# A change to a kernel

A Trainium2 kernel in raw Bass. Each change is traced through the code before it is run; then its result is given, and at the end why.

## The inputs

From the reference program:

~~~python
kernel_name = 'mk_xattn_ffn_d2_seqx_r8_df4a0a'
~~~

The reference program's inputs, by name, type and shape:

~~~text
x: float32 [64, 64, 128]
ctx_768: float32 [64, 64, 96]
mask_BxS_bf1: bool [64, 64]
mask_BxS2_bf1: bool [64, 64]
L0_xattn_Wq: float32 [128, 128]
L0_xattn_Wk: float32 [96, 128]
L0_xattn_Wv: float32 [96, 128]
L0_xattn_W_film_in: float32 [128, 256]
L0_xattn_b_film_in: float32 [256]
L0_xattn_W_film_out: float32 [128, 256]
L0_xattn_b_film_out: float32 [256]
L0_xattn_g_norm_in: float32 [128]
L0_xattn_b_norm_in: float32 [128]
L0_xattn_g_norm_out: float32 [128]
L0_xattn_b_norm_out: float32 [128]
L0_xattn_g_ffn: float32 [128]
L0_xattn_b_ffn: float32 [128]
L0_xattn_W1: float32 [128, 512]
L0_xattn_b1: float32 [512]
L0_xattn_W2: float32 [512, 128]
L0_xattn_b2: float32 [128]
L0_xattn_log_dt: float32 [128]
L0_xattn_A_re: float32 [128, 64]
L0_xattn_A_im: float32 [128, 64]
L0_xattn_C_re: float32 [128, 64]
L0_xattn_C_im: float32 [128, 64]
L0_xattn_D_skip: float32 [128]
L0_xattn_mod_gate: float32 []
L0_ffn_rw1: float32 [128, 512]
L0_ffn_rb1: float32 [512]
L0_ffn_rw2: float32 [512, 8]
L0_ffn_rb2: float32 [8]
L0_ffn_ew1: float32 [8, 128, 512]
L0_ffn_eb1: float32 [8, 512]
L0_ffn_ew2: float32 [8, 512, 128]
L0_ffn_eb2: float32 [8, 128]
L1_xattn_Wq: float32 [128, 128]
L1_xattn_bq: float32 [128]
L1_xattn_Wk: float32 [96, 128]
L1_xattn_bk: float32 [128]
L1_xattn_Wv: float32 [96, 128]
L1_xattn_bv: float32 [128]
L1_xattn_Wo: float32 [128, 128]
L1_xattn_bo: float32 [128]
L1_xattn_scale: float32 [1]
L1_ffn_Wg: float32 [8, 128]
L1_ffn_W1: float32 [8, 256, 128]
L1_ffn_b1: float32 [8, 256]
L1_ffn_A1: float32 [8, 16, 128]
L1_ffn_B1: float32 [8, 256, 16]
L1_ffn_W2: float32 [8, 128, 256]
L1_ffn_b2: float32 [8, 128]
L1_ffn_A2: float32 [8, 16, 256]
L1_ffn_B2: float32 [8, 128, 16]
L1_ffn_W3: float32 [8, 256, 128]
L1_ffn_b3: float32 [8, 256]
L1_ffn_A3: float32 [8, 16, 128]
L1_ffn_B3: float32 [8, 256, 16]
~~~

## The kernel

This version passes the check below. Parts that the changes do not touch are left out, as marked.

~~~python
from contextlib import ExitStack
import numpy as np
import concourse.bass as bass
from concourse import mybir
F32 = mybir.dt.float32
U8 = mybir.dt.uint8
I32 = mybir.dt.int32
U32 = mybir.dt.uint32
F32R = mybir.dt.float32r
ALU = mybir.AluOpType
ACT = mybir.ActivationFunctionType
AX = mybir.AxisListType
P = 128
B, T, D = 64, 64, 128
DC = 96
NT = B * T // P
TB = 4
NBLK = NT // TB
H0, DH0 = 4, 32
H1, DH1 = 16, 8
KTOP = 32
NS = 64
HID = 512
NE = 8
# ... lines 25 to 29 left out
TAKEN = -3e38
# ... lines 31 to 40 left out
class Steps:
    def __init__(self, eng, sem):
        self.eng, self.sem, self.n = eng, sem, 0
    def did(self, ins):
        ins.then_inc(self.sem, 1)
        self.n += 1
    def wait(self):
        self.eng.wait_ge(self.sem, self.n)
    def then(self, ins):
        self.did(ins)
        self.wait()
    def passed(self):
        self.eng.sem_inc(self.sem, 1)
        self.n += 1
        self.wait()
    def clear(self):
# ... lines 57 to 62 stand in the diff
        self.own, self.before = [], []
    def sb(self, name, shape, dt=F32, ctx=None):
        return (ctx or self.ctx).enter_context(self.nc.sbuf_tensor(name, shape, dt))
    def ps(self, name, shape, ctx, dt=F32):
        return ctx.enter_context(self.nc.psum_tensor(name, shape, dt))
    def sem(self, name):
        self.own.append(self.nc.alloc_semaphore(name=name))
        return self.own[-1]
    def end_phase(self):
        for h in self.own:
# ... lines 73 to 75 left out
        self.own, self.before = [], self.own
class Tile:
    def __init__(self, t, k, j, fixed):
        self.t, self.k, self.j, self.fixed = t, k, j, fixed
    def by(self, d):
        q = self.j + d
        return Tile(self.t + d, self.k + q // 2, q % 2, self.fixed)
    def real(self):
        return not self.fixed or 0 <= self.t < NT
def sweep(eng, slot, first, lo, hi, last):
    for t in range(first, lo):
        slot(Tile(t, t // 2, t % 2, True))
    with eng.Fori(0, (hi - lo) // 2) as i:
# ... lines 89 to 94 stand in the diff
        eng.wait_ge(sem, n)
def wide(ap, shape):
    return ap.to_broadcast(shape)
def block_statistics(dve, step, src, w):
    for k in range(TB):
        step.did(dve.bn_stats(w["st"][:, k, :], src[:, k, :]))
    step.wait()
# ... lines 102 to 104 left out
def inverse_root(pool, step, w, done):
# ... lines 106 to 115 left out
    m.then_inc(done, 1)
def normalise_block(dve, out, src, w):
    for k in range(TB):
        m = dve.tensor_scalar(out[:, k, :], src[:, k, :], w["mv"][:, k, 0:1], w["rstd"][:, k:k + 1], ALU.subtract, ALU.mult)
    return m
def setup(nc, C, A, G):
    with ExitStack() as ctx:
        vrow = C.sb("vrow", [NVEC, D], ctx=ctx)
        mk8 = C.sb("mk8", [P, NT, T], U8, ctx)
        tm8 = C.sb("tm8", [NT, P], U8, ctx)
# ... lines 126 to 132 stand in the diff
        big = C.sb("big", [P, 8, 2, NS], ctx=ctx)
        ctm = C.sb("ctm", [P, 2, 8, NS], ctx=ctx)
        kpad = C.sb("kpad", [P, P], ctx=ctx)
        st = C.sb("st", [P, NT, 6], ctx=ctx)
        w = {n: C.sb("w_" + n, [P, NT] + k, ctx=ctx) for n, k in (("mv", [2]), ("v", []), ("a", []), ("rstd", []))}
        shift = C.sb("shift", [P, NT], ctx=ctx)
# ... lines 139 to 147 stand in the diff
            def _(sp):
                xv = A["x"].rearrange("(n b) t d -> (b t) n d", b=2)
                for k in range(4):
                    sp.dma_start(G.X[:, 8 * k:8 * k + 8, :], xv[:, 8 * k:8 * k + 8, :]).then_inc(x_loaded[k], 16)
# ... lines 152 to 160 stand in the diff
                    sp.dma_start(mk8[T * b2:T * b2 + T, :, :], src).then_inc(s["masks"], 16)
# ... lines 162 to 168 stand in the diff
                sp.wait_ge(s["kpad"], 1)
                sp.dma_start(G.kd, kpad[:]).then_inc(s["kd"], 16)
                sp.wait_ge(s["kd"], 16)
            @block.gpsimd
            def _(pool):
                pool.memset(G.ident[:], 0.0).then_inc(s["zero"], 1)
                pool.memset(G.triu[:], 1.0).then_inc(s["zero"], 1)
                pool.memset(G.ones[:], 1.0).then_inc(s["zero"], 1)
                pool.memset(G.onesrow[:], 1.0).then_inc(s["zero"], 1)
                pool.wait_ge(s["zero"], 4)
                pool.affine_select(out=G.ident[:], in_=G.ident[:], compare_op=ALU.not_equal, fill=1.0,
                                   base=0, pattern=[[-1, P]], channel_multiplier=1).then_inc(s["ident"], 1)
                pool.affine_select(out=G.triu[:], in_=G.triu[:], compare_op=ALU.is_gt, fill=0.0,
                                   base=0, pattern=[[1, P]], channel_multiplier=-1).then_inc(s["ident"], 1)
                for e in range(NE):
                    pool.memset(G.iota8[:, e:e + 1], float(e - NE)).then_inc(s["ident"], 1)
                pool.memset(kpad[:, 0:T], 0.0).then_inc(s["ident"], 1)
                step = Steps(pool, s["step"])
                pool.wait_ge(s["var"], 1)
                inverse_root(pool, step, w, s["root"])
                pool.wait_ge(s["root"], 1)
                step.then(pool.tensor_tensor(shift[:], w["mv"][:, :, 0], w["rstd"][:], ALU.mult))
                pool.tensor_scalar(shift[:], shift[:], -1.0, None, ALU.mult).then_inc(s["shift"], 1)
                var2 = w2["mv"][:, :, 1]
                step.then(pool.tensor_tensor(var2, w["rstd"][:], w["rstd"][:], ALU.mult))
                step.then(pool.tensor_tensor(var2, var2, w["mv"][:, :, 1], ALU.mult))
                inverse_root(pool, step, w2, s["root"])
                pool.wait_ge(s["masks"], 48)
# ... lines 197 to 209 stand in the diff
                pe.wait_ge(s["vec"], 16 * len(VEC))
# ... lines 211 to 216 stand in the diff
                act.dma_start(kin[:, 1, :], A["L0_xattn_A_im"]).then_inc(s["kin"], 16)
                act.dma_start(kin[:, 2, :], A["L0_xattn_C_re"]).then_inc(s["kin"], 16)
                act.dma_start(kin[:, 3, :], A["L0_xattn_C_im"]).then_inc(s["kin"], 16)
                for name, (at, n) in VEC.items():
                    src = A[name]
                    if len(src.shape) == 1:
                        src = src.rearrange("(c p) -> c p", p=D)
                    else:
                        src = src.rearrange("e (c p) -> (e c) p", p=D)
                    act.dma_start(vrow[at:at + n, :], src).then_inc(s["vec"], 16)
                act.preload_act_table(ACT.Exp)
                act.wait_ge(s["vec_ps"], 1)
                act.activation(G.vec[:], psv[:, 0:NVEC], ACT.Copy).then_inc(s["vec_sb"], 1)
                act.wait_ge(s["vec_sb"], 1)
                at = VEC["L0_xattn_log_dt"][0]
                act.activation(G.dt[:], G.vec[:, at:at + 1], ACT.Exp).then_inc(s["exp"], 1)
                act.wait_ge(s["args"], 1)
                act.activation(kt[:, 3, :], kt[:, 0, :], ACT.Exp).then_inc(s["exp"], 1)
                act.wait_ge(s["args"], 2)
                act.activation(kt[:, 4:6, :], kt[:, 4:6, :], ACT.Sin).then_inc(s["trig"], 1)
                act.wait_ge(s["shift"], 1)
                for t in range(NT):
                    act.activation(G.XT[:, t, :], G.X[:, t, :], ACT.Identity, scale=w["rstd"][:, t:t + 1],
# ... lines 240 to 245 stand in the diff
                for k in range(4):
                    dve.wait_ge(x_loaded[k], 16)
                    for t in range(8 * k, 8 * k + 8):
                        step.did(dve.bn_stats(st[:, t, :], G.X[:, t, :]))
                step.wait()
                for t in range(NT):
                    m = dve.bn_aggr(w["mv"][:, t, :], st[:, t, :])
                m.then_inc(s["var"], 1)
                TT, TS = dve.tensor_tensor, dve.tensor_scalar
                dve.wait_ge(s["kin"], 64)
                dve.wait_ge(s["exp"], 1)
                TS(kt[:, 0, :], kin[:, 0, :], G.dt[:, 0:1], None, ALU.mult).then_inc(s["args"], 1)
# ... lines 258 to 268 left out
                TS(kt[:, 4:6, :], kt[:, 4:6, :], float(np.float32(3.1415925)), float(np.float32(-3.1415925)),
                   ALU.min, ALU.max).then_inc(s["args"], 1)
                dve.wait_ge(s["exp"], 2)
                dve.wait_ge(s["trig"], 1)
# ... lines 273 to 316 left out
                dve.wait_ge(s["ident"], 11)
                for a in range(8):
                    u = wide(zU[:, a:a + 1, :, :], [P, 8, 2, NS])
                    step.then(TT(big[:], zV[:], u, ALU.mult))
                    step.then(dve.tensor_reduce(kpad[:, T + 8 * a:T + 8 * a + 8],
                                                big[:].rearrange("p b c n -> p b (c n)"), AX.X, ALU.add))
                at = VEC["L0_xattn_D_skip"][0]
                TT(kpad[:, T:T + 1], kpad[:, T:T + 1], G.vec[:, at:at + 1], ALU.add).then_inc(s["kpad"], 1)
                dve.wait_ge(s["kpad"], 1)
def first_attention(nc, C, A, G):
    scale = 1.0 / float(np.sqrt(DH0).astype(np.float32))
# ... lines 328 to 354 stand in the diff
                    return ctx_v[bass.ds(t * P, P), :]
                def slot(x):
                    a, c = x.by(3), x.by(-1)
                    if a.real():
                        after(sp, s["turned"], a.t - 1)
                        sp.dma_start(cs[a.j][:], rows(a.t)).then_inc(loaded[a.j], 16)
# ... lines 361 to 375 stand in the diff
                        after(pool, s["attn_turned"], m.t - 1)
                        step.did(pool.tensor_tensor(pr[m.j][:, 0:2, :], pr[m.j][:, 0:2, :], pr[m.j][:, 2:4, :], ALU.add))
                        step.wait()
                        pool.tensor_tensor(at[m.j][:, 0:T], pr[m.j][:, 0, :], pr[m.j][:, 1, :], ALU.add).then_inc(s["attn"], 1)
                    if x.real():
# ... lines 381 to 424 stand in the diff
                        pe.wait_ge(again[j], (vec.k + 1) * 16)
                        pe.matmul(psb[j][0:DC, P:2 * P], cb[j][:], abd[j][:], start=True, stop=True).then_inc(s["u"], 1)
                    if qk.real():
                        j = qk.j
                        pe.wait_ge(s["turned_sb"], qk.t + 1)
                        pe.matmul(psa[j][:, 256:384], G.wq[:], xf[j][:], start=True, stop=True)
                        pe.matmul(psa[j][:, 384:512], G.wk[:], cf[j][:], start=True, stop=True).then_inc(s["qk"], 1)
                    if score.real():
                        j = score.j
                        pe.wait_ge(s["qk_sb"], score.t + 1)
                        after(pe, s["scores_sb"], score.t - 1)
                        for b2 in range(2):
# ... lines 437 to 450 stand in the diff
                copy = lambda out, in_: act.activation(out, in_, ACT.Copy)
                def slot(x):
                    turn, qk, attn, vec, film = (x.by(d) for d in (3, 2, -1, -2, -3))
                    if turn.real():
                        j = turn.j
                        act.wait_ge(s["turned"], turn.t + 1)
                        after(act, s["ctx_kept"], turn.t - 1)
                        copy(xf[j][:], psa[j][:, 0:P])
# ... lines 459 to 465 stand in the diff
                    if qk.real():
                        j = qk.j
                        act.wait_ge(s["qk"], qk.t + 1)
                        after(act, s["scores"], qk.t - 1)
                        copy(qt[j][:], psa[j][:, 256:384])
                        for h in range(H0):
                            rows = slice(DH0 * h, DH0 * h + DH0)
                            m = copy(kb[j][rows, :, h, :], psa[j][rows, 384:512].rearrange("p (b g) -> p b g", b=2))
                        m.then_inc(s["qk_sb"], 1)
                    if film.real():
                        act.wait_ge(s["film"], film.t + 1)
# ... lines 477 to 528 stand in the diff
    with ExitStack() as ctx:
        toe = [C.sb(f"toe{j}", [P, CH, P], ctx=ctx) for j in range(2)]
        psy = [C.ps(f"psy{j}", [P, CH, NT], ctx) for j in range(2)]
        ym = [C.sb(f"ym{j}", [P, NT, CH], ctx=ctx) for j in range(2)]
        yn = [C.sb(f"yn{j}", [P, NT, CH], ctx=ctx) for j in range(2)]
        flip = C.sb("flip", [P, P], ctx=ctx)
        psr = [C.ps(f"psr{j}", [P, TB, D], ctx) for j in range(2)]
        s = {n: C.sem("conv_" + n) for n in ("zero", "flip", "y", "y_film", "y_sum", "step", "rev", "rev_sb")}
        loaded = [C.sem(f"conv_toeplitz_loaded{j}") for j in range(2)]
        with nc.Block() as block:
            @block.sync
            def _(sp):
                sp.wait_ge(s["zero"], 2)
                for g in range(NG):
# ... lines 543 to 545 left out
                    for b2 in range(2):
                        src = bass.AP(G.kd.tensor, g * (CH * P) + 1, [[1, T], [P, CH], [1, T]])
                        sp.dma_start(toe[j][T * b2:T * b2 + T, :, T * b2:T * b2 + T], src).then_inc(loaded[j], 16)
            @block.gpsimd
            def _(pool):
# ... lines 551 to 558 left out
                for j in range(2):
                    pool.memset(toe[j][:], 0.0).then_inc(s["zero"], 1)
                with pool.Fori(0, NG // 2) as i:
                    for j in range(2):
# ... lines 563 to 565 left out
                        pool.tensor_tensor(yn[j][:], ym[j][:], G.FO[:, :, bass.ds(g * CH + D, CH)], ALU.add).then_inc(s["step"], 1)
                        pool.wait_ge(s["step"], g + 1)
                        pool.tensor_tensor(G.XT[:, :, ch], G.XT[:, :, ch], yn[j][:], ALU.add).then_inc(s["y_sum"], 1)
                pool.wait_ge(s["y_sum"], NG + 2)
            @block.tensor
            def _(pe):
                pe.wait_ge(s["flip"], 3)
                with pe.Fori(0, NBLK // 2) as i:
                    for j in range(2):
                        b = i * 2 + j
                        pe.wait_ge(s["rev_sb"], b + 1)
                        pe.matmul(psr[j][:], flip[:], G.XM[:, bass.ds(b * TB, TB), :], start=True, stop=True).then_inc(s["rev"], 1)
# ... lines 578 to 588 left out
            def _(act):
                act.sem_inc(s["rev_sb"], 2)
                act.preload_act_table(ACT.Copy)
                with act.Fori(0, NBLK // 2) as i:
                    for j in range(2):
                        b = i * 2 + j
                        act.wait_ge(s["rev"], b + 1)
                        act.activation(G.XM[:, bass.ds(b * TB, TB), :], psr[j][:], ACT.Copy).then_inc(s["rev_sb"], 1)
            @block.vector
            def _(dve):
                dve.sem_inc(s["y_film"], 2)
                with dve.Fori(0, NG // 2) as i:
                    for j in range(2):
# ... lines 602 to 604 left out
                        dve.tensor_tensor(ym[j][:], psy[j][:].rearrange("p c b -> p b c"),
                                          G.FO[:, :, bass.ds(g * CH, CH)], ALU.mult).then_inc(s["y_film"], 1)
def fold_weights(C, A, G, ctx):
    NC = HE // P
    def two(name, shape):
        return [C.sb(f"fold_{name}{j}", shape, ctx=ctx) for j in range(2)]
# ... lines 611 to 617 left out
    psb = C.ps("fold_psb", [P, 512], ctx)
    psb2 = C.ps("fold_psb2", [P, 512], ctx)
    s = {n: C.sem("fold_" + n) for n in ("bt", "bt_sb", "w", "w_sb")}
    loaded = [C.sem(f"fold_loaded{j}") for j in range(2)]
# ... lines 622 to 662 left out
def turn_rows(nc, C, A, G, tag, gather=False):
    with ExitStack() as ctx:
        def two(name, shape):
            return [C.sb(f"{tag}{name}{j}", shape, ctx=ctx) for j in range(2)]
        xs = two("xs", [P, TB, D])
# ... lines 668 to 770 left out
def first_mlp_and_router(nc, C, A, G, clear, load):
    gv, bv = VEC["L0_xattn_g_ffn"][0], VEC["L0_xattn_b_ffn"][0]
    b1, rb1 = VEC["L0_xattn_b1"][0], VEC["L0_ffn_rb1"][0]
    NH = HID // P
    with ExitStack() as ctx:
        def two(name, shape):
            return [C.sb(f"{name}{j}", shape, ctx=ctx) for j in range(2)]
# ... lines 778 to 780 left out
        xs, xf, xf1 = two("mlp_xs", [P, TB, D]), two("mlp_xf", [D, TB * P]), two("rt_xf", [D, TB * P])
        hs, rs = two("mlp_hs", [P, NH, TB * P]), two("rt_rs", [P, NH, TB * P])
# ... lines 783 to 800 left out
        var, root = ([C.sem(f"mlp_{n}{q}") for q in range(3)] for n in ("var", "root"))
# ... lines 802 to 804 left out
        with nc.Block() as block:
# ... lines 806 to 908 left out
            def _(dve):
                step = Steps(dve, s["dve"])
                dve.wait_ge(s["weights"], 8 * 16)
                for t in range(-2, NBLK + 2):
                    close, last = t - 1, t - 2
# ... lines 914 to 948 left out
                src, k = 0, 1
                while k < NT:
                    dve.tensor_copy(run[1 - src][:, 0:k, :], run[src][:, 0:k, :])
                    step.then(dve.tensor_tensor(run[1 - src][:, k:NT, :], run[src][:, k:NT, :], run[src][:, 0:NT - k, :], ALU.add))
                    src, k = 1 - src, 2 * k
# ... lines 954 to 964 left out
                slot, keep = w["m"][:, 0, :], w["m"][:, 1, :]
# ... lines 966 to 978 left out
def prepare_biases(C, A, tag, name, ctx):
    gs = C.sb(tag + "gs", [P, NBLK, TB, 32], ctx=ctx)
    bd = C.sb(tag + "bd", [P, TB, D], ctx=ctx)
    zero, loaded = C.sem(tag + "zero"), C.sem(tag + "loaded")
    def clear(pool):
        pool.memset(bd[:], 0.0).then_inc(zero, 1)
        pool.memset(gs[:], 0.0).then_inc(zero, 1)
# ... lines 986 to 991 left out
def add_gated_biases(nc, C, G, tag, memory, beside=None):
# ... lines 993 to 1036 left out
def first_experts(nc, C, A, G):
    eb1 = VEC["L0_ffn_eb1"][0]
    S = CAP // P
    with ExitStack() as ctx:
# ... lines 1041 to 1057 left out
        with nc.Block() as block:
# ... lines 1059 to 1076 left out
            def _(pe):
                def turn(e):
# ... lines 1079 to 1117 left out
                    dve.tensor_copy(xt[e % 2][:], pst[:]).then_inc(s["turned_sb"], 1)
# ... lines 1119 to 1121 left out
def second_attention(nc, C, A, G):
    bqi, bki, bvi = (VEC["L1_xattn_" + n][0] for n in ("bq", "bk", "bv"))
    HG = 4
    W = 2 * (DH1 + 1)
    with ExitStack() as ctx:
        def two(name, shape):
            return [C.sb(f"a1_{name}{j}", shape, ctx=ctx) for j in range(2)]
        wq, wk, wv, wo = (C.sb("a1_w" + n, [k, D], ctx=ctx) for n, k in (("q", D), ("k", DC), ("v", DC), ("o", D)))
# ... lines 1130 to 1136 left out
        mx, dd, pp = two("mx", [P, H1]), two("dd", [P, H1, T]), two("pp", [P, H1, T])
# ... lines 1138 to 1140 left out
        pss = [C.ps(f"a1_pss{h}", [P, 2, 512], ctx) for h in range(2)]
# ... lines 1142 to 1146 left out
        with nc.Block() as block:
            SWEEP = (-2, 3, 29, NT + 1)
# ... lines 1149 to 1155 left out
            def _(pool):
# ... lines 1157 to 1171 left out
                pool.sem_inc(s["zero"], 1)
                def slot(x):
                    g = x.by(1)
                    if g.real():
                        after(pool, s["v"], g.t - 1)
                        pool.tensor_copy(c2[g.j][:], G.ctxT[:, bass.ds(g.t * P, P)]).then_inc(s["c2"], 1)
                sweep(pool, slot, *SWEEP)
            @block.tensor
            def _(pe):
                pe.wait_ge(s["weights"], 96)
                def scores(g, half):
# ... lines 1183 to 1194 left out
                def slot(x):
# ... lines 1196 to 1232 left out
            def _(act):
# ... lines 1234 to 1236 left out
                ident = ACT.Identity
                def exp(x, half):
# ... lines 1239 to 1242 left out
                def slot(x):
                    a, g, c = x.by(2), x.by(1), x.by(-1)
                    exp(x, 1)
                    if c.real():
                        act.wait_ge(s["o_turned"], c.t + 1)
                        act.activation(of[c.j][:], pso[:, 384:512], ident, bias=G.vec[:, bvi:bvi + 1]).then_inc(s["of"], 1)
                    if g.real():
                        act.wait_ge(s["v"], g.t + 1)
                    if a.real():
                        act.wait_ge(s["qk"], a.t + 1)
                        act.activation(qt[a.j][:], psx[:, 0:P], ident, scale=sca[:, 0:1], bias=bqs[:, 0:1])
                        k = psx[:, P:2 * P].rearrange("p (b k) -> p b k", b=2)
                        for h in range(HG):
                            m = act.activation(kb[a.j][:, :, h, :], k, ident, scale=m4[:, h:h + 1], bias=bk4[:, h:h + 1])
                        m.then_inc(s["qk_sb"], 1)
                    if g.real():
                        v = psx[:, 2 * P:3 * P].rearrange("p (k c d) -> p k c d", c=2, d=DH1)
                        for b in range(2):
                            for odd in range(2):
                                m = act.activation(vb[g.j][T * odd:T * odd + T, b, :, odd, 0:DH1],
                                                   v[T * b:T * b + T, :, odd, :], ACT.Copy)
                        m.then_inc(s["v_sb"], 1)
                    if x.real():
                        for half in range(2):
                            act.wait_ge(s["turned"], x.t * 2 + half + 1)
                            act.activation(pt[x.j][:, 4 * half:4 * half + 4, :], psp[half][:], ACT.Copy).then_inc(s["turned_sb"], 1)
                    exp(g, 0)
                sweep(act, slot, *SWEEP)
            @block.vector
            def _(dve):
# ... lines 1273 to 1277 left out
                dve.sem_inc(s["ready"], 1)
                step.then(dve.tensor_tensor(G.X[:], G.X[:], wide(bo[:].unsqueeze(1), [P, NT, D]), ALU.add))
                step.clear()
                def centre(g, half):
# ... lines 1282 to 1285 left out
                    src = pss[half][:, :, 0:HG * T].rearrange("p g (h k) -> p g h k", h=HG)
# ... lines 1287 to 1290 left out
                    dve.tensor_tensor(out, src, wide(m.unsqueeze(3), [P, 2, HG, T]), ALU.subtract).then_inc(s["scores_sb"], 1)
                def slot(x):
                    g, c = x.by(1), x.by(-1)
                    if c.real():
                        dve.wait_ge(s["o"], c.t + 1)
                        o = pso[:, 0:2 * W * (H1 // 2)].rearrange("p (k b c d) -> p b k c d", b=2, c=2, d=DH1 + 1)
                        r = rc[c.j][:].rearrange("p (k c) -> p k c", c=2)
                        y = oo[c.j][:].rearrange("p (k c) d -> p k c d", c=2)
                        for b in range(2):
                            rows = slice(T * b, T * b + T)
                            step.did(dve.reciprocal(r[rows], o[rows, b, :, :, DH1]))
                        step.wait()
                        for b in range(2):
                            rows = slice(T * b, T * b + T)
                            m = dve.tensor_tensor(y[rows], o[rows, b, :, :, 0:DH1], wide(r[rows].unsqueeze(3), [T, H1 // 2, 2, DH1]), ALU.mult)
                        m.then_inc(s["o_sb"], 1)
                    centre(g, 0)
                    if c.real():
                        dve.wait_ge(s["y"], c.t + 1)
                        row = G.X[:, c.t, :]
                        dve.tensor_tensor(row, row, pso[:, 384:512], ALU.add).then_inc(s["x"], 1)
                    centre(g, 1)
                    if g.real() or c.real():
                        step.clear()
                sweep(dve, slot, *SWEEP)
def second_router(nc, C, A, G, clear, load):
    with ExitStack() as ctx:
# ... lines 1318 to 1321 left out
        psw = C.ps("g1_psw", [P, NE], ctx)
# ... lines 1323 to 1356 left out
def second_experts(nc, C, A, G):
    b1i, b3i = VEC["L1_ffn_b1"][0], VEC["L1_ffn_b3"][0]
    NC = HE // P
    with ExitStack() as ctx:
        def two(name, shape, dt=F32):
            return [C.sb(f"e1_{name}{j}", shape, dt, ctx=ctx) for j in range(2)]
# ... lines 1363 to 1372 left out
        with nc.Block() as block:
# ... lines 1374 to 1393 left out
            def _(pe):
# ... lines 1395 to 1402 left out
                def slot(e, b, n, j):
                    if isinstance(b, int) and b == 0:
                        pe.wait_ge(s["w_low"], e + 1)
                    if e == 0:
                        pe.wait_ge(s["x_low"], b + 1)
                    x, xl = (m[:, bass.ds(b * TB * P, TB * P)] for m in (XH, XL))
                    for c in range(NC):
                        for m in range(2):
                            after(pe, hh_sb[c], n)
                            pe.matmul(psh[m][c][:], wh[e % 2][:, m, c, :], x, start=True, stop=False)
                            pe.matmul(psh[m][c][:], wh[e % 2][:, m, c, :], xl, start=False, stop=False)
                            pe.matmul(psh[m][c][:], wl[e % 2][:, m, c, :], x, start=False, stop=True).then_inc(h_ps[m][c], 1)
                    if isinstance(b, int) and b == 0:
                        if e > 0:
                            product(e - 1, n - 1, 1 - j)
                    else:
                        product(e, n - 1, 1 - j)
# ... lines 1420 to 1422 left out
            def _(act):
                act.preload_act_table(ACT.Silu)
                def slot(e, b, n, j):
                    for c in range(NC):
                        k = b1i + NC * e + c
                        act.wait_ge(h_ps[0][c], n + 1)
                        act.activation(sg[j][:, c, :], psh[0][c][:], ACT.Silu, bias=G.vec[:, k:k + 1]).then_inc(silu[c], 1)
# ... lines 1430 to 1440 left out
            def _(dve):
                def cut(e):
                    dve.tensor_copy(wh[e % 2][:], G.w13[:, e, :, :, :]).then_inc(s["w_high"], 1)
                def take(e, b, n, j):
# ... lines 1445 to 1447 left out
                    for k in range(TB):
                        row = G.X[:, bass.ds(b * TB + k, 1), :].rearrange("p a d -> p (a d)")
# ... lines 1450 to 1452 left out
                def slot(e, b, n, j):
                    for c in range(NC):
                        k = b3i + NC * e + c
                        dve.wait_ge(h_ps[1][c], n + 1)
                        dve.wait_ge(silu[c], n + 1)
                        dve.scalar_tensor_tensor(hh[j][:, c, :], psh[1][c][:], G.vec[:, k:k + 1], sg[j][:, c, :],
                                                 ALU.add, ALU.mult).then_inc(hh_sb[c], 1)
                    if isinstance(b, int) and b == 0:
                        if e > 0:
                            take(e - 1, NBLK - 1, n - 1, 1 - j)
                    else:
                        take(e, b - 1, n - 1, 1 - j)
# ... lines 1465 to 1471 left out
def program(nc, A, out, last=99):
    with ExitStack() as ctx:
        C, G = Chip(nc, ctx), Globals()
        G.kd = nc.dram_tensor("s4d_kernel", (D, P), F32, kind="Internal").ap()
        G.slots_in = nc.dram_tensor("slots_in", (NE * CAP + 2 * B * T, D), F32, kind="Internal").ap()
        G.slots_out = nc.dram_tensor("slots_out", (NE * CAP, D), F32, kind="Internal").ap()
        G.out = out
        G.X = C.sb("X", [P, NT, D])
        G.XT = C.sb("XT", [P, NT, D])
        G.ctxT = C.sb("ctxT", [DC, B * T])
        G.ident = C.sb("ident", [P, P])
        G.triu = C.sb("triu", [P, P])
        G.ones = C.sb("ones", [P, P])
        G.onesrow = C.sb("onesrow", [1, P])
        G.iota8 = C.sb("iota8", [P, NE])
        G.vec = C.sb("vec", [P, NVEC])
        G.tmask = C.sb("tmask", [P, NT])
        G.mg = C.sb("mg", [P, 1])
        G.dt = C.sb("dt", [P, 1])
        G.rstd2 = C.sb("rstd2", [P, NT])
        with ExitStack() as early:
            G.XM = C.sb("XM", [P, NT, D], ctx=early)
            G.FO = C.sb("FO", [P, NT, 256], ctx=early)
            G.pen = C.sb("pen", [P, NT, T], ctx=early)
            G.gin = C.sb("gin", [P, D], ctx=early)
            G.bin = C.sb("bin", [P, D], ctx=early)
# ... lines 1498 to 1505 stand in the diff
                first_attention(nc, C, A, G)
                C.end_phase()
            if last >= 2:
                convolution(nc, C, A, G)
                C.end_phase()
        with ExitStack() as late:
# ... lines 1512 to 1518 left out
            if last >= 3:
                with ExitStack() as ctx2:
                    memory, clear, load = prepare_biases(C, A, "gb0_", "L0_ffn_eb2", ctx2)
# ... lines 1522 to 1533 left out
            if last >= 8:
                turn_rows(nc, C, A, G, "turn3_")
                C.end_phase()
                with ExitStack() as ctx2:
                    memory, clear, load = prepare_biases(C, A, "gb1_", "L1_ffn_b2", ctx2)
# ... lines 1539 to 1546 left out
def kernel(**inputs):
# ... lines 1548 to 1550 left out
    arrays, args = {}, {}
    for name, a in inputs.items():
        a = np.ascontiguousarray(a)
        arrays[f"in_{name}"] = a
        args[name] = nc.dram_tensor(f"in_{name}", a.shape, mybir.dt.from_np(a.dtype), kind="ExternalInput").ap()
# ... lines 1556 to 1559 left out
~~~

## The check

Each version is built for the chip and then run in the instruction-level simulator with its race detector on. The run must end, and the outputs must be finite and agree with the reference within bounds. A version can fail by a data race, a semaphore race, a deadlock, NaN or inf, wrong values, a read of memory that it has not written, or a refusal by the build. The simulator fills memory that was never written with NaN and refuses most reads of bytes that still belong to an earlier tile.

## Change 1, to the kernel above

~~~diff
--- before.py
+++ after.py
@@ -57,6 +57,15 @@
         self.wait()
         self.eng.sem_clear(self.sem)
         self.n = 0
+class Marks:
+    def __init__(self, eng, sem):
+        self.eng, self.sem, self.n = eng, sem, 0
+    def did(self, ins):
+        ins.then_inc(self.sem, 1)
+        self.n += 1
+        return self.n
+    def wait(self, n):
+        self.eng.wait_ge(self.sem, n)
 class Chip:
     def __init__(self, nc, ctx):
         self.nc, self.ctx = nc, ctx
@@ -89,6 +98,9 @@
         for q in range(2):
             slot(Tile(i * 2 + (lo + q), i + (lo + q) // 2, (lo + q) % 2, False))
     for t in range(hi, last):
+        slot(Tile(t, t // 2, t % 2, True))
+def march(slot, first, last):
+    for t in range(first, last):
         slot(Tile(t, t // 2, t % 2, True))
 def after(eng, sem, n):
     if not isinstance(n, int) or n > 0:
@@ -126,7 +138,8 @@
         tmf = C.sb("tmf", [NT, P], ctx=ctx)
         kin = C.sb("kin", [P, 4, NS], ctx=ctx)
         film0 = C.sb("film0", [P, 512], ctx=ctx)
-        frow0 = C.sb("frow0", [1, 512], ctx=ctx)
+        fmg = C.sb("fmg", [P, 512], ctx=ctx)
+        wvt = C.sb("wvt", [D, DC], ctx=ctx)
         kt = C.sb("kt", [P, 16, NS], ctx=ctx)
         zV = C.sb("zV", [P, 8, 2, NS], ctx=ctx)
         zU = C.sb("zU", [P, 8, 2, NS], ctx=ctx)
@@ -139,9 +152,11 @@
         w2 = {"mv": C.sb("w_mv2", [P, NT, 2], ctx=ctx), "v": C.sb("w_v2", [P, NT], ctx=ctx), "a": w["a"], "rstd": G.rstd2}
         psv = C.ps("psv", [P, 512], ctx)
         pst = C.ps("pst", [P, 512], ctx)
+        psw = C.ps("psw", [P, 512], ctx)
         s = {n: C.sem("setup_" + n) for n in (
             "kin", "vec", "masks", "film", "rest", "zero", "ident", "vec_ps", "vec_sb",
-            "exp", "args", "trig", "var", "root", "shift", "kpad", "kd", "dve", "act", "pool", "step", "tmf", "tm_ps")}
+            "exp", "args", "trig", "var", "root", "shift", "kpad", "kd", "dve", "act", "pool", "step", "tmf", "tm_ps",
+            "wv", "wvt_ps", "wvt", "film_mg", "fold_ps", "fold")}
         x_loaded = [C.sem(f"setup_x{k}") for k in range(4)]
         with nc.Block() as block:
             @block.sync
@@ -152,9 +167,10 @@
                 for k, name in enumerate(("L0_xattn_W_film_in", "L0_xattn_W_film_out")):
                     sp.dma_start(film0[:, 256 * k:256 * k + 256], A[name]).then_inc(s["film"], 16)
                 for k, name in enumerate(("L0_xattn_b_film_in", "L0_xattn_b_film_out")):
-                    sp.dma_start(frow0[:, 256 * k:256 * k + 256],
+                    sp.dma_start(G.filmw[DC:DC + 1, 256 * k:256 * k + 256],
                                  A[name].rearrange("(a n) -> a n", a=1)).then_inc(s["film"], 16)
                 sp.dma_start(G.mg[:], A["L0_xattn_mod_gate"].partition_broadcast(P)).then_inc(s["film"], 16)
+                sp.dma_start(G.wv[:], A["L0_xattn_Wv"]).then_inc(s["wv"], 16)
                 m = A["mask_BxS2_bf1"]
                 for b2 in range(2):
                     src = bass.AP(m.tensor, b2 * T, [[0, T], [2 * T, NT], [1, T]])
@@ -162,7 +178,7 @@
                 sp.dma_start(tm8[:], A["mask_BxS_bf1"].rearrange("(n b) t -> n (b t)", b=2)).then_inc(s["masks"], 16)
                 loads = [(G.gin[:], A["L0_xattn_g_norm_in"].partition_broadcast(P)),
                          (G.bin[:], A["L0_xattn_b_norm_in"].partition_broadcast(P)),
-                         (G.wq[:], A["L0_xattn_Wq"]), (G.wk[:], A["L0_xattn_Wk"]), (G.wv[:], A["L0_xattn_Wv"])]
+                         (G.wq[:], A["L0_xattn_Wq"]), (G.wk[:], A["L0_xattn_Wk"])]
                 for dst, src in loads:
                     sp.dma_start(dst, src).then_inc(s["rest"], 16)
                 sp.wait_ge(s["rest"], 16 * len(loads))
@@ -197,13 +213,15 @@
                 pool.tensor_scalar(G.pen[:], mk8[:], -MASKED, MASKED, ALU.mult, ALU.add).then_inc(s["pool"], 1)
                 pool.tensor_copy(tmf[:], tm8[:]).then_inc(s["tmf"], 1)
                 pool.wait_ge(s["film"], 80)
-                pool.tensor_scalar(G.film[:], film0[:], G.mg[:, 0:1], None, ALU.mult).then_inc(s["pool"], 1)
-                pool.tensor_scalar(G.frow[:], frow0[:], G.mg[0:1, 0:1], None, ALU.mult).then_inc(s["pool"], 1)
-                pool.wait_ge(s["pool"], 3)
+                pool.tensor_scalar(fmg[:], film0[:], G.mg[:, 0:1], None, ALU.mult).then_inc(s["film_mg"], 1)
+                row = G.filmw[DC:DC + 1, :]
+                pool.wait_ge(s["film_mg"], 1)
+                pool.tensor_scalar(row, row, G.mg[DC:DC + 1, 0:1], None, ALU.mult).then_inc(s["pool"], 1)
+                pool.wait_ge(s["pool"], 2)
                 for k in range(2):
-                    pool.tensor_scalar(G.frow[:, 256 * k:256 * k + D], G.frow[:, 256 * k:256 * k + D],
-                                       1.0, None, ALU.add).then_inc(s["pool"], 1)
-                pool.wait_ge(s["pool"], 5)
+                    one = G.filmw[DC:DC + 1, 256 * k:256 * k + D]
+                    pool.tensor_scalar(one, one, 1.0, None, ALU.add).then_inc(s["pool"], 1)
+                pool.wait_ge(s["pool"], 4)
             @block.tensor
             def _(pe):
                 pe.wait_ge(s["ident"], 1)
@@ -211,6 +229,11 @@
                 pe.transpose(psv[:, 0:NVEC], vrow[:], G.ident[0:NVEC, 0:NVEC]).then_inc(s["vec_ps"], 1)
                 pe.wait_ge(s["tmf"], 1)
                 pe.transpose(pst[:, 0:NT], tmf[:], G.ident[0:NT, 0:NT]).then_inc(s["tm_ps"], 1)
+                pe.wait_ge(s["wv"], 16)
+                pe.transpose(psv[:, P:P + DC], G.wv[:], G.ident[0:DC, 0:DC]).then_inc(s["wvt_ps"], 1)
+                pe.wait_ge(s["wvt"], 1)
+                pe.wait_ge(s["film_mg"], 1)
+                pe.matmul(psw[0:DC, :], wvt[:], fmg[:], start=True, stop=True).then_inc(s["fold_ps"], 1)
             @block.scalar
             def _(act):
                 act.dma_start(kin[:, 0, :], A["L0_xattn_A_re"]).then_inc(s["kin"], 16)
@@ -240,6 +263,10 @@
                                    bias=shift[:, t:t + 1])
                 act.wait_ge(s["tm_ps"], 1)
                 act.activation(G.tmask[:], pst[:, 0:NT], ACT.Copy, scale=1.0 / H0).then_inc(s["vec_sb"], 1)
+                act.wait_ge(s["wvt_ps"], 1)
+                act.activation(wvt[:], psv[:, P:P + DC], ACT.Copy).then_inc(s["wvt"], 1)
+                act.wait_ge(s["fold_ps"], 1)
+                act.activation(G.filmw[0:DC, :], psw[0:DC, :], ACT.Copy).then_inc(s["fold"], 1)
             @block.vector
             def _(dve):
                 step = Steps(dve, s["dve"])
@@ -328,27 +355,26 @@
     with ExitStack() as ctx:
         def two(name, shape):
             return [C.sb(f"{name}{j}", shape, ctx=ctx) for j in range(2)]
-        xs, cs, cb = two("xs", [P, D]), two("cs", [P, DC]), two("cb", [P, DC])
+        cs, cb = two("cs", [P, DC]), two("cb", [P, DC])
         xf, cf = two("xf", [D, P]), two("cf", [DC, P])
         qt, kb = two("qt", [P, P]), two("kb", [P, 2, H0, T])
         sc, wk_, m8 = two("sc", [P, H0, T]), two("work", [P, H0, T]), two("m8", [P, H0, 4, 8])
         dd, ee, pr = two("dd", [P, H0, T]), two("ee", [P, H0, T]), two("pr", [P, H0, T])
         rs, at, abd = two("rs", [P, 2, H0]), two("at", [P, P]), two("abd", [P, P])
-        us, ct, fi = two("us", [DC, P]), two("ct", [D, P]), two("fi", [P, 256])
+        us, fi = two("us", [DC + 1, P]), two("fi", [P, 256])
         xn = C.sb("xn", [P, D], ctx=ctx)
         psa = [C.ps(f"psa{j}", [P, 512], ctx) for j in range(2)]
         pss = [C.ps(f"pss{j}", [P, 512], ctx) for j in range(2)]
         psb = [C.ps(f"psb{j}", [P, 512], ctx) for j in range(2)]
         psf = [C.ps(f"psf{j}", [P, 512], ctx) for j in range(2)]
         s = {n: C.sem("att0_" + n) for n in (
-            "xs", "turned", "turned_sb", "qk", "qk_sb", "scores", "scores_sb", "max", "diff", "exp",
-            "attn", "attn_turned", "attn_sb", "u", "u_sb", "c", "c_sb", "film", "film_sb", "mod",
+            "turned", "turned_sb", "qk", "qk_sb", "scores", "scores_sb", "max", "diff", "exp",
+            "attn", "attn_turned", "attn_sb", "u", "u_sb", "film", "film_sb", "mod",
             "ctx_kept", "zero", "weights", "dve", "pool")}
         loaded = [C.sem(f"att0_ctx_loaded{j}") for j in range(2)]
         again = [C.sem(f"att0_ctx_again{j}") for j in range(2)]
         ctx_v = A["ctx_768"].rearrange("b t d -> (b t) d")
         with nc.Block() as block:
-            SWEEP = (-3, 5, 27)
             @block.sync
             def _(sp):
                 def rows(t):
@@ -361,15 +387,16 @@
                     if c.real():
                         after(sp, s["u"], c.t - 1)
                         sp.dma_start(cb[c.j][:], rows(c.t)).then_inc(again[c.j], 16)
-                sweep(sp, slot, *SWEEP, NT + 1)
+                march(slot, -3, NT + 1)
             @block.gpsimd
             def _(pool):
                 step = Steps(pool, s["pool"])
                 for j in range(2):
                     for m in (kb[j], abd[j], at[j]):
                         pool.memset(m[:], 0.0).then_inc(s["zero"], 1)
+                    pool.memset(us[j][DC:DC + 1, :], 1.0).then_inc(s["zero"], 1)
                 def slot(x):
-                    j, a, g, c, m = x.j, x.by(3), x.by(4), x.by(-4), x.by(-1)
+                    j, a, c, m = x.j, x.by(3), x.by(-4), x.by(-1)
                     if m.real():
                         pool.wait_ge(s["weights"], m.t + 1)
                         step.then(pool.tensor_tensor(pr[m.j][:], pr[m.j][:], wide(rs[m.j][:, 1, :].unsqueeze(2), [P, H0, T]), ALU.mult))
@@ -381,44 +408,35 @@
                         pool.wait_ge(s["max"], x.t + 1)
                         pool.tensor_tensor(dd[j][:], sc[j][:], wide(m8[j][:, :, 0, 0:1], [P, H0, T]),
                                            ALU.subtract).then_inc(s["diff"], 1)
-                    if g.real():
-                        after(pool, s["turned"], g.t - 1)
-                        pool.tensor_copy(xs[g.j][:], G.XT[:, g.t, :]).then_inc(s["xs"], 1)
                     if a.real():
                         pool.wait_ge(s["turned_sb"], a.t + 1)
                         pool.tensor_copy(G.ctxT[:, bass.ds(a.t * P, P)], cf[a.j][:]).then_inc(s["ctx_kept"], 1)
                     if c.real():
-                        step.then(pool.tensor_tensor(xn[:], G.XT[:, c.t, :], wide(G.rstd2[:, bass.ds(c.t, 1)], [P, D]), ALU.mult))
+                        step.then(pool.tensor_tensor(xn[:], G.XT[:, c.t, :], wide(G.rstd2[:, c.t:c.t + 1], [P, D]), ALU.mult))
                         step.then(pool.tensor_tensor(xn[:], xn[:], G.gin[:], ALU.mult))
                         step.then(pool.tensor_tensor(xn[:], xn[:], G.bin[:], ALU.add))
                         pool.wait_ge(s["film_sb"], c.t + 1)
                         step.then(pool.tensor_tensor(xn[:], xn[:], fi[c.j][:, 0:D], ALU.mult))
                         pool.tensor_tensor(G.XM[:, c.t, :], xn[:], fi[c.j][:, D:2 * D], ALU.add).then_inc(s["mod"], 1)
-                    if m.real() or c.real():
-                        step.clear()
                     if c.real():
                         pool.wait_ge(s["mod"], c.t + 1)
-                for j in range(1):
-                    pool.tensor_copy(xs[j][:], G.XT[:, j, :]).then_inc(s["xs"], 1)
-                sweep(pool, slot, *SWEEP, NT + 4)
+                march(slot, -3, NT + 4)
             @block.tensor
             def _(pe):
-                pe.wait_ge(s["zero"], 6)
+                pe.wait_ge(s["zero"], 8)
                 def slot(x):
                     turn, qk, score, attn, vec, film = (x.by(d) for d in (3, 2, 1, -1, -2, -3))
                     if turn.real():
                         j = turn.j
-                        pe.wait_ge(s["xs"], turn.t + 1)
                         after(pe, s["qk_sb"], turn.t - 1)
-                        pe.transpose(psa[j][:, 0:P], xs[j][:], G.ident[:])
+                        pe.transpose(psa[j][:, 0:P], G.XT[:, turn.t, :], G.ident[:])
                         pe.wait_ge(loaded[j], (turn.k + 1) * 16)
                         pe.transpose(psa[j][0:DC, P:2 * P], cs[j][:], G.ident[:]).then_inc(s["turned"], 1)
                     if film.real():
                         j = film.j
-                        pe.wait_ge(s["c_sb"], film.t + 1)
+                        pe.wait_ge(s["u_sb"], film.t + 1)
                         after(pe, s["film_sb"], film.t - 1)
-                        pe.matmul(psf[j][:], ct[j][:], G.film[:], start=True, stop=False)
-                        pe.matmul(psf[j][:], G.onesrow[:], G.frow[:], start=False, stop=True).then_inc(s["film"], 1)
+                        pe.matmul(psf[j][:], us[j][:], G.filmw[:], start=True, stop=True).then_inc(s["film"], 1)
                     if vec.real():
                         j = vec.j
                         pe.wait_ge(s["attn_sb"], vec.t + 1)
@@ -437,14 +455,11 @@
                             mm = pe.matmul(pss[j][T * b2:T * b2 + T, 0:H0 * T], qt[j][:, T * b2:T * b2 + T],
                                            kb[j][:, b2, :, :], start=True, stop=True)
                         mm.then_inc(s["scores"], 1)
-                    if vec.real():
-                        pe.wait_ge(s["u_sb"], vec.t + 1)
-                        pe.matmul(psb[vec.j][:, 256:384], G.wv[:], us[vec.j][:], start=True, stop=True).then_inc(s["c"], 1)
                     if attn.real():
                         pe.wait_ge(s["attn"], attn.t + 1)
-                        after(pe, s["c_sb"], attn.t - 1)
+                        after(pe, s["u_sb"], attn.t - 1)
                         pe.transpose(psb[attn.j][:, 0:P], at[attn.j][:], G.ident[:]).then_inc(s["attn_turned"], 1)
-                sweep(pe, slot, *SWEEP, NT + 3)
+                march(slot, -3, NT + 3)
             @block.scalar
             def _(act):
                 act.preload_act_table(ACT.Exp)
@@ -459,7 +474,7 @@
                         copy(cf[j][:], psa[j][0:DC, P:2 * P]).then_inc(s["turned_sb"], 1)
                     if vec.real():
                         act.wait_ge(s["u"], vec.t + 1)
-                        copy(us[vec.j][:], psb[vec.j][0:DC, P:2 * P]).then_inc(s["u_sb"], 1)
+                        copy(us[vec.j][0:DC, :], psb[vec.j][0:DC, P:2 * P]).then_inc(s["u_sb"], 1)
                     if x.real():
                         act.wait_ge(s["diff"], x.t + 1)
                         act.activation(ee[x.j][:], dd[x.j][:], ACT.Exp, scale=scale).then_inc(s["exp"], 1)
@@ -477,52 +492,69 @@
                         after(act, s["mod"], film.t - 1)
                         copy(fi[film.j][:], psf[film.j][:, 0:256])
                         copy(G.FO[:, film.t, :], psf[film.j][:, 256:512]).then_inc(s["film_sb"], 1)
-                    if vec.real():
-                        act.wait_ge(s["c"], vec.t + 1)
-                        copy(ct[vec.j][:], psb[vec.j][:, 256:384]).then_inc(s["c_sb"], 1)
                     if attn.real():
                         j = attn.j
                         act.wait_ge(s["attn_turned"], attn.t + 1)
                         copy(abd[j][0:T, 0:T], psb[j][0:T, 0:T])
                         copy(abd[j][T:P, T:P], psb[j][0:T, T:P]).then_inc(s["attn_sb"], 1)
-                sweep(act, slot, *SWEEP, NT + 3)
+                march(slot, -3, NT + 3)
             @block.vector
             def _(dve):
-                dve.wait_ge(s["zero"], 6)
-                step = Steps(dve, s["dve"])
-                def select(x):
-                    t, j = x.t, x.j
-                    dve.wait_ge(s["scores"], t + 1)
-                    dve.tensor_tensor(sc[j][:], pss[j][:, 0:H0 * T].rearrange("p (h g) -> p h g", h=H0),
-                                      wide(G.pen[:, bass.ds(t, 1), :], [P, H0, T]), ALU.add).then_inc(s["scores_sb"], 1)
-                    dve.wait_ge(s["scores_sb"], t + 1)
-                    step.passed()
-                    src = sc[j]
-                    for r in range(KTOP // 8):
-                        for h in range(H0):
-                            mx = dve.max(m8[j][:, h, r, :], src[:, h, :])
-                            if r == 0 and h == H0 - 1:
-                                mx.then_inc(s["max"], 1)
-                            else:
-                                step.did(mx)
-                        if r == 0:
-                            dve.wait_ge(s["max"], t + 1)
-                            step.passed()
+                dve.wait_ge(s["zero"], 8)
+                own = Marks(dve, s["dve"])
+                flat = lambda m: m[:].rearrange("p h g -> p (h g)")
+                last = {}
+                def top(x, r, src, ready):
+                    marks = []
+                    for h in range(H0):
+                        if r > 0:
+                            own.wait(ready[h])
+                        mx = dve.max(m8[x.j][:, h, r, :], src[:, h, :])
+                        if r == 0 and h == H0 - 1:
+                            mx.then_inc(s["max"], 1)
                         else:
-                            step.wait()
-                        for h in range(H0):
-                            step.did(dve.match_replace(wk_[j][:, h, :], m8[j][:, h, r, :], src[:, h, :], TAKEN))
-                        step.wait()
-                        src = wk_[j]
-                    dve.wait_ge(s["exp"], t + 1)
-                    flat = lambda m: m[j][:].rearrange("p h g -> p (h g)")
-                    after(dve, s["attn"], t - 1)
-                    step.then(dve.scalar_tensor_tensor(flat(pr), flat(wk_), TAKEN / 3, flat(ee), ALU.is_le, ALU.mult))
-                    step.then(dve.tensor_reduce(rs[j][:, 0, :], pr[j][:], AX.X, ALU.add))
-                    step.then(dve.reciprocal(rs[j][:, 1, :], rs[j][:, 0, :]))
-                    dve.tensor_scalar(rs[j][:, 1, :], rs[j][:, 1, :], G.tmask[:, bass.ds(t, 1)], None, ALU.mult).then_inc(s["weights"], 1)
-                    step.clear()
-                sweep(dve, select, 0, 2, NT, NT)
+                            marks.append(own.did(mx))
+                    return marks
+                def replace(x, r, src, h, found):
+                    if r == 0 and h == H0 - 1:
+                        dve.wait_ge(s["max"], x.t + 1)
+                    else:
+                        own.wait(found[h])
+                    return own.did(dve.match_replace(wk_[x.j][:, h, :], m8[x.j][:, h, r, :], src[:, h, :], TAKEN))
+                def slot(x):
+                    t, j, p = x.t, x.j, x.by(-1)
+                    if p.real():
+                        dve.wait_ge(s["exp"], p.t + 1)
+                        after(dve, s["attn"], p.t - 1)
+                        own.wait(last[p.t])
+                        masked = own.did(dve.scalar_tensor_tensor(flat(pr[p.j]), flat(wk_[p.j]), TAKEN / 3, flat(ee[p.j]),
+                                                                  ALU.is_le, ALU.mult))
+                    if x.real():
+                        dve.wait_ge(s["scores"], t + 1)
+                        dve.tensor_tensor(sc[j][:], pss[j][:, 0:H0 * T].rearrange("p (h g) -> p h g", h=H0),
+                                          wide(G.pen[:, t:t + 1, :], [P, H0, T]), ALU.add).then_inc(s["scores_sb"], 1)
+                    if p.real():
+                        own.wait(masked)
+                        summed = own.did(dve.tensor_reduce(rs[p.j][:, 0, :], pr[p.j][:], AX.X, ALU.add))
+                    if x.real():
+                        dve.wait_ge(s["scores_sb"], t + 1)
+                        found = top(x, 0, sc[j], None)
+                    if p.real():
+                        own.wait(summed)
+                        inverse = own.did(dve.reciprocal(rs[p.j][:, 1, :], rs[p.j][:, 0, :]))
+                    if x.real():
+                        done = [replace(x, 0, sc[j], h, found) for h in range(2)]
+                    if p.real():
+                        own.wait(inverse)
+                        dve.tensor_scalar(rs[p.j][:, 1, :], rs[p.j][:, 1, :], G.tmask[:, p.t:p.t + 1], None,
+                                          ALU.mult).then_inc(s["weights"], 1)
+                    if x.real():
+                        done += [replace(x, 0, sc[j], h, found) for h in range(2, H0)]
+                        for r in range(1, KTOP // 8):
+                            found = top(x, r, wk_[j], done)
+                            done = [replace(x, r, wk_[j], h, found) for h in range(H0)]
+                        last[t] = done[-1]
+                march(slot, 0, NT + 1)
 def convolution(nc, C, A, G):
     CH = 16
     NG = D // CH
@@ -1498,8 +1530,7 @@
             G.wq = C.sb("wq", [P, P], ctx=early)
             G.wk = C.sb("wk", [DC, P], ctx=early)
             G.wv = C.sb("wv", [DC, D], ctx=early)
-            G.film = C.sb("film", [P, 512], ctx=early)
-            G.frow = C.sb("frow", [1, 512], ctx=early)
+            G.filmw = C.sb("filmw", [DC + 1, 512], ctx=early)
             setup(nc, C, A, G)
             C.end_phase()
             if last >= 1:
~~~

### Trace

1. Hunks in order.
 - `Marks`: a cumulative own-semaphore counter. `march`: a fully unrolled sweep.
 - Setup buffers: `frow0` goes; `fmg` [128,512], `wvt` [128,96], PSUM `psw` and five semaphores arrive.
 - Setup sync: film biases go to `G.filmw[96:97]`; `G.wv` moves to semaphore `wv`.
 - Setup gpsimd: `fmg`, then the row of `G.filmw`; `pool` counts change.
 - Setup tensor: transpose of `G.wv` into `psv[:, 128:224]`, matmul into `psw[0:96]`.
 - Setup scalar: `wvt` and `G.filmw[0:96]` copies.
 - Attention: `xs`, `ct` and semaphores `xs`, `c`, `c_sb` go; `us` grows to 97 rows; `march` replaces `sweep`.
 - Attention vector: `select` becomes a two-tile interleave.
 - Globals: `film`, `frow` become `filmw` [97,512].

2. Is the algebra kept? Before, c = Wv^T u, then c^T film + frow. Now `wvt` is Wv^T [128,96], so `psw[0:DC] = wvt.T @ fmg` = Wv·(mg·film), [96,512]. `us` [97,128] against `filmw` [97,512] gives u^T Wv film + row, row 96 of `us` being 1.0. The row is mg·bias, plus 1 at columns 0:128 and 256:384, as before. Equal up to rounding, and downstream of the top-k selection.

3. Who writes `filmw`? Rows 0..95: ScalarE after `fold_ps`. Row 96: two DMAs, then gpsimd. `film` counts 2 + 2 + 1 DMAs = 80, so `wait_ge(s["film"], 80)` covers all. `pool` counts pen 1, row 2, ones 3 and 4; waits 2 and 4 agree. `us[j][96:97]` is written by the memset; `zero` reaches 2·(3+1) = 8, which `pe.wait_ge(s["zero"], 8)` and the vector wait match. ScalarE writes only `us[0:DC]`, disjoint partitions. Operands start at partition 0 or 96 and gpsimd touches only SBUF, so each is legal. Two 2 KiB film/row allocations become one, and setup grows only by `wvt`'s 384 bytes; space closes.

4. Setup progress: TensorE waits `tmf`, `wv`, then `wvt` and `film_mg`. ScalarE reaches `wvt_ps` after `tm_ps`, which TensorE gave earlier. Gpsimd gives `film_mg` without needing TensorE. No cycle.

5. Setup PSUM banks. `psv` is [128,512] fp32, exactly one bank. ScalarE reads `act.activation(G.vec[:], psv[:, 0:NVEC], ACT.Copy).then_inc(s["vec_sb"], 1)` after `vec_ps`. TensorE now writes `psv[:, P:P + DC]` in that same bank, all quadrants. What orders the read before the write? TensorE waits only `tmf` 1 and `wv` 16 between its two `psv` writes. `wv` comes from sync, which waits for nothing of ScalarE before it. `tmf` comes from gpsimd after `zero`, `var`, `root`, `masks`; `var` comes from VectorE after `x_loaded` only. No printed link in that chain waits for `vec_sb`, `exp` or anything ScalarE did. `inverse_root` is left out in part, and its arguments name only `step`, `w` and `root`.

6. Does different columns save it? The Trainium skill's PSUM page says a TensorE write and a ScalarE read of one bank × quadrant collide even at disjoint columns, and that guarding must be by bank. The bytes do not overlap, and in time the `tmf` chain (2 MiB of X, 32 statistics, two inverse roots) probably ends well after the `G.vec` copy. That is likelihood, not order. Elsewhere the code guards such pairs: `act.wait_ge(s["v"], g.t + 1)` precedes reads of other columns of `psx`. The suspicion stands as an unordered bank pair. `pst` and `psw` are other banks.

7. Attention indices: x=-3 has k=-2, j=1; `by(3)` gives t=0, q=4, k=0, j=0. x=15 gives `by(-3)` t=12, k=6, j=0. Last: gpsimd x=35, `by(-4)` t=31; TensorE x=34, film t=31; VectorE x=32, p=31. All tiles are covered.

8. `psb` and `us`. The transpose for tile t waits `u_sb` ≥ t-1, so tile t-2's read of the bank is finished; the `vec` matmul waits `attn_sb`. For `us[j]`, ScalarE at slot x writes tile x-2; film x-4 must have read it. ScalarE waited `film` ≥ x-3 in slot x-1. Closed. `psf` keeps its `film_sb` wait. `G.XT[:, turn.t, :]` is written in setup and only read here.

9. VectorE slots. Does `own.wait(found[0])` get satisfied by another increment? The engine is a strict FIFO, per the Trainium skill's TensorE page, and each mark is the n-th increment, so n means the first n completions. For r=0, `found` has three marks; h=3 uses `max`, matching the branch. In r≥1, `ready[h]` guards each in-place `wk_` row. `last[t]` is the final replace, covering all rows before `masked`. Later, `wk_[j]` is rewritten at t+2, after `masked` was waited in slot t+1.

10. `sc[j]` at t against gpsimd's difference at t-2: VectorE waited `exp` ≥ t for p=t-1, which follows `diff` t-1 and so t-2. `rs[j][:,1]` and `pr[j]`: `after(dve, s["attn"], p.t - 1)` proves gpsimd finished tile p-2. Closed.

11. Deadlock in the interleave? VectorE slot x needs `scores` x (TensorE slot x-1), `exp` x-1 (ScalarE slot x-1, after gpsimd slot x-1). TensorE slot x-1 follows attn x-3 in its slot x-2, needing `weights` x-3 from VectorE slot x-2. Gpsimd slot x waits `weights` x-1 then `max` x, both from VectorE slot x without needing gpsimd slot x. At x=0 only tile 0 is taken, at x=32 only p=31. It progresses. Own counts reach 34·32 = 1088.

12. Weighing: the attention rewrite closes by counts, and the fold is algebraically right. The only open fault is step 5: the `G.vec` read and the `G.wv` transpose share bank `psv` with no wait between. Whether it is reported depends on bank-level ordering being checked rather than actual overlap in time. The forecast leans to a PSUM bank race in setup, with a pass close behind.

Verdict before the run: it fails with a data race (chance of passing: 45 in 100).

### Result

The version failed with a data race.

~~~text
PsumBankConflict: PSUM bank conflict (core 0): PE WRITE(psv) and the earlier Activation READ(psv) both use PSUM bank 0, partitions 0-31, and nothing orders them: the earlier instruction is Activation instruction #17 and engine PE is only synchronized with Activation instructions through #0.
Prior Instruction I-199 : ACT Activation wait:S[setup_vec_ps]>=1 out=[dt.float32@vec_set:[[79, 128], [1, 79]]] in=[dt.float32@psv_set:[[512, 128], [1, 79]], 0, 1, 0] func=ActivationFunctionType.Copy  update:S[setup_vec_sb]++1
Current Instruction I-175 :  PE Matmult wait:S[setup_wv]>=16 out=[dt.float32@psv_set+128:[[512, 128], [1, 96]]] in=[dt.float32@ident_set:[[128, 96], [1, 96]], dt.float32@wv_set:[[128, 96], [1, 128]]] start_tensor_calc=True stop_tensor_calc=True is_transpose=True tile_size=(128, 128) tile_position=(0, 0)  update:S[setup_wvt_ps]++1
~~~

## Trying a fix

Step 5 found it: Activation instruction #17, I-199, reads `psv[:, 0:NVEC]`; PE's I-175 writes column 128 onward of bank 0 after only `setup_wv` >= 16. PE needs the completed read, which `vec_sb` >= 1 proves. The wait belongs before the second transpose into `psv`.

~~~diff
--- before.py
+++ after.py
@@ -231,4 +231,5 @@
                 pe.transpose(pst[:, 0:NT], tmf[:], G.ident[0:NT, 0:NT]).then_inc(s["tm_ps"], 1)
                 pe.wait_ge(s["wv"], 16)
+                pe.wait_ge(s["vec_sb"], 1)
                 pe.transpose(psv[:, P:P + DC], G.wv[:], G.ident[0:DC, 0:DC]).then_inc(s["wvt_ps"], 1)
                 pe.wait_ge(s["wvt"], 1)
~~~

ScalarE gives `vec_sb` 1 when its read of `psv` completes, after `vec_ps`, which TensorE has already given, so no cycle arises. Its second increment follows ScalarE's own wait for 1 and cannot race with the new wait. No space or count changes. `psw` and `pst` have ordered uses. The remaining risk is a fault in the attention rewrite that the setup failure hid; its printed counts close, so a pass is likely. Chance of passing: 84 in 100.

The patched version failed with a data race.

~~~text
RaceCondition: Serialization hazard (Pool instruction with Q7 core 6 writing SBUF partitions 96-111 then Pool instruction with Q7 core 0 writing SBUF partitions 96-111): the earlier instruction is Pool instruction #61 and engine Pool is only synchronized with Pool instructions through #58 when the current instruction issues; two Q7 cores both reading, or both writing, the same 16 SBUF partitions at the same time can corrupt data and hang the Pool engine (seen on trn2 hardware). Make the Pool engine wait for the earlier instruction's completion before it issues the current one.
Earlier instruction:
I-695 :  PL Memset out=[dt.float32@at0_set:[[128, 128], [1, 128]]] mode=Const constant=0  update:S[att0_zero]++1
Current instruction:
I-696 :  PL Memset out=[dt.float32@us0_set+12288:[[128, 1], [1, 128]]] mode=Const constant=1065353216  update:S[att0_zero]++1
~~~

### A second try, on top of the first

The `psv` fault is gone; a second one that it hid now shows. Pool's #61, I-695, clears all 128 partitions of `at0`, so core 6 writes 96-111. I-696 starts at partition 96 of `us0`, byte 12288 = 96 * 128, so core 0 writes there. Pool is synchronized only through #58. The change's line `pool.memset(us[j][DC:DC + 1, :], 1.0)` set it off. After it, j = 1 begins with full-height `kb1`, the same hazard reversed, and the full-height work of `slot` follows j = 1. Each row memset therefore needs a wait on both sides. `zero` stands at 3 and 7 before them, 4 and 8 after, or 4 * j + 3 and 4 * j + 4. In setup the row of `G.filmw` already has such waits: `film_mg` 1, `pool` 2 and 4.

~~~diff
--- before.py
+++ after.py
@@ -396,5 +396,7 @@
                     for m in (kb[j], abd[j], at[j]):
                         pool.memset(m[:], 0.0).then_inc(s["zero"], 1)
+                    pool.wait_ge(s["zero"], 4 * j + 3)
                     pool.memset(us[j][DC:DC + 1, :], 1.0).then_inc(s["zero"], 1)
+                    pool.wait_ge(s["zero"], 4 * j + 4)
                 def slot(x):
                     j, a, c, m = x.j, x.by(3), x.by(-4), x.by(-1)
~~~

Every Pool instruction is complete before each row memset, and each row memset before the next full-height instruction. The waits count only Pool's own earlier increments, so they cannot block, and later increments follow them in order. The total stays 8, which TensorE and VectorE await. No memory is added. The main sweep has not been run yet, so a fault in its counts or its selection order could still appear, though the recount closes. Chance of passing: 85 in 100.

The patched version passed the check.

The pass confirms both repairs together: the `vec_sb` wait orders bank 0, and the waits on `zero` order each row memset on both sides. It cures both faults in the simulator; the patched version was not run on a chip. What it gives up is overlap among Pool's opening memsets. One reading is wrong: "byte 12288 = 96 * 128" counts elements, since a row of `us0` has 128 fp32 elements, 512 bytes. "Each row memset therefore needs a wait on both sides" is also too strong for the far side of j = 1. The first Pool instruction of `slot` waits for `turned_sb` 1, which ScalarE gives after `turned`, which TensorE gives after `zero` 8, so the wait for 4 * j + 4 at j = 1 repeats an order that is already there. The other three waits are needed.

## Why change 1 failed

The rule for `psv` goes by bank and 32-partition quadrant and not by column, and both accesses cover all four quadrants; the Trainium skill's PSUM page gives it. Before the change the printed code wrote `psv` only once, ahead of the `G.vec` read, so no later TensorE write to `psv` needed ordering against that read.

The second fault has a rule of its own. In a Pool compute instruction the Q7 cores are counted from the start partition of the operand. An operand that starts at partition 96 therefore gives partitions 96-111 to core 0, while a full-height operand gives them to core 6. The Trainium skill's GPSIMD page says that consecutive Pool instructions are not a barrier between cores, so program order does not keep the two apart. Before the change `kb`, `abd` and `at` all started at partition 0, and so did `G.frow`, so each core kept its own partitions.

On a chip, overlap would raise `PSUM_COLLISION` and could corrupt the data read. The `tmf` chain likely delays the transpose well past the read, so actual harm is unclear (not run).

The trace in hindsight. The forecast was right about the first failure. Step 5 decided it by following `tmf` and `wv` backwards and finding no ScalarE link, and step 6 applied the rule by bank.

Step 1 is false in "five semaphores arrive": six arrive, namely `wv`, `wvt_ps`, `wvt`, `film_mg`, `fold_ps` and `fold`. Nothing rested on that count.

Step 3 counted `zero` to 8 rightly and called the operands at partition 96 legal, but it did not ask which Q7 core serves that partition in neighbouring Pool instructions. Step 12's "The only open fault is step 5" is therefore false: the row memset of `us[j]` was a second one.

Step 5 leaned partly on the left-out body of `inverse_root`. The message confirms that no ordering came from there. Step 12's doubt, whether bank order is checked without overlap in time, is settled: the check asks for an order. The 34·32 = 1088 own marks of step 11 recount correctly, and the patched version keeps them, so the simulator accepts that count.

To carry over. When a change puts a new TensorE result into unused columns of an existing PSUM tile, list every ScalarE or VectorE access to that bank in the quadrants that the new write touches, and find what orders each before or after it; disjoint columns and a long delay are not an order. When it adds a Pool instruction that starts at another partition than its neighbours, recount the Q7 cores from that start.
